# A change to a kernel

A Trainium2 kernel in raw Bass. Each change is traced through the code before it is run; then its result is given, and at the end why.

## The inputs

From the reference program:

~~~python
kernel_name = 'mk_recurrent_d1_jaxref_r4_60df3b'
~~~

The reference program's inputs, by name, type and shape:

~~~text
L0_attn_x: float32 [8, 512, 256]
L0_attn_w_q: float32 [256, 256]
L0_attn_w_k: float32 [256, 256]
L0_attn_w_v: float32 [256, 256]
L0_ffn_wqkv: float32 [2, 256, 1536]
L0_ffn_q_scale: float32 [2, 64]
L0_ffn_k_scale: float32 [2, 64]
L0_ffn_wo: float32 [2, 512, 256]
L0_ffn_ln_g: float32 [2, 256]
L0_ffn_ln_b: float32 [2, 256]
L0_ffn_w1: float32 [2, 256, 1364]
L0_ffn_b1: float32 [2, 1364]
L0_ffn_w2: float32 [2, 682, 256]
L0_ffn_b2: float32 [2, 256]
~~~

## The kernel

This version passes the check below. Parts that the changes do not touch are left out, as marked.

~~~python
import math
from contextlib import ExitStack
import numpy as np
import concourse.bass as bass
from concourse import mybir
ALU = mybir.AluOpType
ACT = mybir.ActivationFunctionType
AX = mybir.AxisListType
F32 = mybir.dt.float32
F32R = mybir.dt.float32r
BF16 = mybir.dt.bfloat16
P = 128
B, N, D = 8, 512, 256
TT = N // P
KD = D // P
HEADS, DH = 8, 64
INNER = HEADS * DH
HID = int(D * 4 * 2 / 3)
HFULL = HID // P
HREM = HID - HFULL * P
HT = HFULL + 1
HACT = HT - 2
W1T = 2 * HFULL + 1
GATE0 = 64
# ... lines 25 to 43 left out
def along(ap, n):
    return ap.unsqueeze(2).broadcast_to([ap.shape[0], ap.shape[1], n])
def up32(n):
    return (n + 31) // 32 * 32
class Weights:
    def __init__(self, ctx, nc, io):
        def sb(name, shape, dt=F32):
            return ctx.enter_context(nc.sbuf_tensor("w_" + name, shape, dt))
        self.io = io
        self.wq_hi = sb("wq_hi", [P, KD, 3 * INNER], F32R)
        self.wq_lo = sb("wq_lo", [P, KD, 3 * INNER], F32R)
        self.w1_hi = sb("w1_hi", [P, KD, W1T * P], F32R)
        self.w1_lo = sb("w1_lo", [P, KD, W1T * P], F32R)
# ... lines 57 to 60 left out
        self.w2_hi = sb("w2_hi", [P, HT, D], F32R)
        place = up32(nc.sbuf_base)
        self.w2_lo = sb("w2_lo", [P, HT, D], F32R)
        self.w2_raw = nc.alloc_sbuf_tensor_at("w_w2_raw", [P, HT, D], F32, offset=place)
        self.gcol = sb("g", [P, LAYERS, KD])
        self.bcol = sb("b", [P, LAYERS, KD])
        self.b1col = sb("b1", [P, LAYERS, W1T])
        self.b2col = sb("b2", [P, LAYERS, KD])
        self.cosT = sb("cos", [P, LAYERS, TT, 2, DH])
        self.sinT = sb("sin", [P, LAYERS, TT, 2, DH])
        self.maskT = sb("mask", [P, 2 * P], BF16)
        names = ("wq_in0 wq_in1 w1_in small tabs w1pad w2pad wo_in wo_hi wo_lo w2_in w2_hi w2_lo b1pad wq_hi wq_lo w1_hi w1_lo").split()
        self.S = {n: ctx.enter_context(nc.semaphore("w_" + n)) for n in names}
    def load_wqkv(self, sp, layer, stage):
        for k in range(KD):
            sp.dma_start(stage[:, k, :], self.io["wqkv"][layer, k * P:(k + 1) * P]).then_inc(self.S[f"wq_in{k}"], 16)
    def load_w1(self, sp, layer, stage):
        w1 = self.io["w1"][layer].rearrange("(k p) n -> p k n", p=P)
        sp.wait_ge(self.S["w1pad"], layer + 1)
        for s in range(2):
            sp.dma_start(stage[:, :, s * HFULL * P:(s + 1) * HFULL * P], w1[:, :, s * HID:s * HID + HFULL * P]).then_inc(self.S["w1_in"], 16)
            c = 2 * HFULL * P + s * GATE0
            sp.dma_start(stage[:, :, c:c + HREM], w1[:, :, s * HID + HFULL * P:(s + 1) * HID]).then_inc(self.S["w1_in"], 16)
    def load_wo(self, sp, layer):
# ... lines 85 to 91 stand in the diff
        sp.wait_ge(self.S["b1pad"], 1)
        for l in range(LAYERS):
            sp.dma_start(self.cosT[:, l], io["fcos"]).then_inc(small, 16)
            sp.dma_start(self.sinT[:, l], io["fsin"]).then_inc(small, 16)
            for j, n in enumerate(("q_scale", "k_scale")):
                row = io[n][l:l + 1, :]
                sp.dma_start(scl[:, l, j, :], row.broadcast_to([P, DH])).then_inc(small, 16)
                for s in range(2):
                    sp.dma_start(scls[:, l, j, s * DH // 2:(s + 1) * DH // 2],
                                 row[:, (1 - s) * DH // 2:(2 - s) * DH // 2].broadcast_to([P, DH // 2])).then_inc(small, 16)
            for dst, n in ((self.gcol, "ln_g"), (self.bcol, "ln_b"), (self.b2col, "b2")):
                sp.dma_start(dst[:, l, :], io[n][l].rearrange("(k p) -> p k", p=P), allow_slow_non_contiguous=True).then_inc(small, 16)
            b1 = io["b1"][l]
            for s in range(2):
                full = b1[s * HID:s * HID + HFULL * P].rearrange("(j p) -> p j", p=P)
                sp.dma_start(self.b1col[:, l, s * HFULL:(s + 1) * HFULL], full, allow_slow_non_contiguous=True).then_inc(small, 16)
                rest = b1[s * HID + HFULL * P:(s + 1) * HID].rearrange("(p j) -> p j", j=1)
                sp.dma_start(self.b1col[s * GATE0:s * GATE0 + HREM, l, 2 * HFULL:W1T], rest, allow_slow_non_contiguous=True).then_inc(small, 16)
    SMALL = 16 * (1 + LAYERS * (2 + 2 * 3 + 3 + 4))
    def high_wqkv(self, act, layer, stage, c):
        for k in range(KD):
            act.wait_ge(self.S[f"wq_in{k}"], 16 * (layer + 1))
        cols = slice(c * INNER, (c + 1) * INNER)
        act.activation(self.wq_hi[:, :, cols], stage[:, :, cols], ACT.Copy).then_inc(self.S["wq_hi"], 1)
    def high_w1(self, act, layer, stage, k):
        act.wait_ge(self.S["w1_in"], 64 * (layer + 1))
        act.activation(self.w1_hi[:, k, :], stage[:, k, :], ACT.Copy).then_inc(self.S["w1_hi"], 1)
    def low_wqkv(self, dve, layer, stage, c):
        dve.wait_ge(self.S["wq_hi"], 3 * layer + c + 1)
        cols = slice(c * INNER, (c + 1) * INNER)
        dve.tensor_tensor(self.wq_lo[:, :, cols], stage[:, :, cols], self.wq_hi[:, :, cols].bitcast(F32), ALU.subtract).then_inc(self.S["wq_lo"], 1)
    def low_w1(self, dve, layer, stage, k):
        dve.wait_ge(self.S["w1_hi"], KD * layer + k + 1)
        dve.tensor_tensor(self.w1_lo[:, k, :], stage[:, k, :], self.w1_hi[:, k, :].bitcast(F32), ALU.subtract).then_inc(self.S["w1_lo"], 1)
    def high_wo(self, act, layer):
        act.wait_ge(self.S["wo_in"], 16 * (layer + 1))
        act.activation(self.wo_hi[:, :, :], self.wo_raw[:, :, :], ACT.Copy).then_inc(self.S["wo_hi"], 1)
# ... lines 129 to 146 stand in the diff
            place = up32(nc.sbuf_base)
            return place, ctx.enter_context(nc.sbuf_tensor("l_" + name, shape, dt))
        def pb(name, n=1):
            return ctx.enter_context(nc.psum_tensor("l_" + name, [P, 512 * n], F32))
        self.att_at, self.att = sb("att", [P, 2, B * TT * D])
        self.ffn_at, self.ffn = sb("ffn", [P, 6, N])
        self.u_hi_at, self.u_hi = sb("u_hi", [P, HT, N], F32R)
        self.u_lo_at, self.u_lo = sb("u_lo", [P, HT, N], F32R)
        self.ring = [pb("ring0"), pb("ring1")]
# ... lines 156 to 162 stand in the diff
class Places:
    def __init__(self, nc, start, size):
        self.nc, self.next, self.end = nc, start, start + size
    def sb(self, name, shape, dt=F32):
        t = self.nc.alloc_sbuf_tensor_at(name, shape, dt, offset=self.next)
        self.next += math.prod(shape[1:]) * (2 if dt == BF16 else 4)
        assert self.next <= self.end
        return t
def attention_programs(nc, ctx, io, W, C, xT, ident, identb, ones, epsc, first_high, first_low, first_projection,
                       first_squares, first_inverse, first_zeros, first_rotation):
    def small(name, shape, dt=F32):
        return ctx.enter_context(nc.sbuf_tensor(name, shape, dt))
    def sem(name):
        return ctx.enter_context(nc.semaphore("a_" + name))
    QKW = 2 * D
    front = Places(nc, C.att_at, 2 * B * TT * D * 4)
    whi = front.sb("aw_hi", [P, KD, 3 * D], F32R)
    wlo = front.sb("aw_lo", [P, KD, 3 * D], F32R)
    tables = front.sb("a_tables", [P, 3 * TT * D])
# ... lines 182 to 189 left out
    stage1 = nc.alloc_sbuf_tensor_at("aw_stage1", [P, KD, W1T * P], F32, offset=place)
    wraw = stage_q[:, 0, :].rearrange("p (k n) -> p k n", k=3 * KD)
    rot = front.sb("a_rot", [P, TT, QKW])
    back = Places(nc, C.ffn_at, 6 * N * 4)
# ... lines 194 to 197 left out
    back = Places(nc, C.u_hi_at, HT * N * 4)
    Pr = back.sb("a_p", [P, TT, N])
    V = back.sb("a_v", [P, TT, D])
    back = Places(nc, C.u_lo_at, HT * N * 4)
# ... lines 202 to 211 left out
    ring = C.ring
    psS = (C.psS[:, 0:512], C.psS[:, 512:1024])
    psP = (C.psF[:, 0:512], C.psF[:, 512:1024])
    psT, psO = C.psP[:, 0:512], C.psP[:, 512:1024]
# ... lines 216 to 220 left out
    S = {n: sem(n) for n in names}
    S["proj_sb"], S["o_sb"], S["out_dma"] = C.a_proj, C.a_out, C.a_dma
    x_v = io["x"].rearrange("b (t p) d -> b p t d", p=P)
    s_v = io["s"].rearrange("b (t p) d -> b p t d", p=P)
# ... lines 225 to 238 left out
    def sync(sp):
        sp.dma_start(x_in[:, :, :], x_v[0]).then_inc(S["x_in0"], 16)
        for j, w in enumerate(("wq", "wk", "wv")):
            if j == 0:
                sp.dma_start(ident[:, :], io["ident"]).then_inc(S["id_in"], 16)
            sp.dma_start(wraw[:, KD * j:KD * (j + 1), :], io[w].rearrange("(k p) d -> p k d", p=P)).then_inc(S[f"w_in{j}"], 16)
        sp.dma_start(cosT[:, :, :], io["acos"]).then_inc(S["c_in"], 16)
        sp.dma_start(sinT[:, :, :], io["asin"]).then_inc(S["c_in"], 16)
        sp.dma_start(maskT[:, :], io["amask"]).then_inc(S["c_in"], 16)
# ... lines 248 to 267 left out
    def gpsimd(pool):
        pool.wait_ge(S["c_in"], 48)
        def layer_tables():
            pool.wait_ge(WS["small"], W.SMALL)
            for l in range(LAYERS):
                for tab, s in ((W.cosT, scl), (W.sinT, scls)):
                    rows = tab[:, l].rearrange("p t j d -> p t (j d)")
                    pool.tensor_tensor(rows, rows, s[:, l].rearrange("p j d -> p (j d)").unsqueeze(1).broadcast_to([P, TT, 2 * DH]), ALU.mult).then_inc(WS["tabs"], 1)
        def step(i, front, back):
            if front:
                for t in range(TT):
# ... lines 279 to 282 left out
                    tab = sinT[:, t, :].rearrange("p (c s) -> p c s", s=2).unsqueeze(1).broadcast_to([P, 2, D // 2, 2])
                    pool.tensor_tensor(dst[:, :, :, 0], src[:, :, :, 1], tab[:, :, :, 0], ALU.mult).then_inc(S["t2_done"], 1)
                    pool.tensor_tensor(dst[:, :, :, 1], src[:, :, :, 0], tab[:, :, :, 1], ALU.mult).then_inc(S["t2_done"], 1)
            if isinstance(i, int) and B - 3 <= i < B:
                pool.wait_ge(S["rot_done"], TT * (i + 1))
            if isinstance(i, int) and i == B - 3:
# ... lines 289 to 291 left out
                pool.memset(stage1[:, :, 2 * HFULL * P:], 0.0).then_inc(WS["w1pad"], 1)
# ... lines 293 to 301 left out
    def scalar(act):
        act.preload_act_table_set(NLE)
        def proj(i, t):
            n = TILES * i + t
            ge(act, S["proj_ps"], n + 1)
            if t < TT:
                ge(act, S["rot_done"], TT * i + t - 1)
                act.activation(raw[:, t % 2, :], ring[t % 2][:, :], ACT.Copy).then_inc(S["proj_sb"], 1)
            else:
                act.activation(V[:, t - TT, :], ring[t % 2][:, 0:D], ACT.Copy).then_inc(S["proj_sb"], 1)
        def norm(i):
            ge(act, S["agg"], i + 1)
            act.activation(lnv[:, :], mv[:, :, 1], ACT.Ln, bias=epsc[:, 0:1]).then_inc(S["lnv"], 1)
            ge(act, S["lnv"], i + 1)
            act.activation(rstd[:, :], lnv[:, :], ACT.Exp, scale=-0.5).then_inc(S["rstd"], 1)
        def high(i):
            ge(act, S["xT_ps"], i + 1)
            for k in (1, 0):
                act.activation(hhi[:, k, :], ring[k][:, :], ACT.Copy).then_inc(S["xT_hi"], 1)
        def copy_x(i):
            ge(act, S["xT_lo"], KD * i + 1)
            act.activation(xT[:, bass.ds(i, 1), X1:X1 + N], ring[1][:, :].unsqueeze(1), ACT.Copy).then_inc(S["xT_sb"], 1)
        def softmax(i, t):
            w = (t + 1) * P
            ge(act, S["m_bias"], TT * (i - 1) + t + 1)
            act.activation(Pr[:, t, 0:w], psS[t % 2][:, 0:w], ACT.Exp, bias=nb[:, t:t + 1],
                           accum_out=sums[:, t:t + 1]).then_inc(S["exp_done"], 1)
        def out(i, t, bank=psO):
# ... lines 330 to 333 left out
            act.activation(O[:, t, :], bank[:, 0:D], ACT.Copy, scale=rinv[:, t:t + 1]).then_inc(S["o_sb"], 1)
        def qk_evac(i, t):
            ge(act, S["qkT_ps"], TT * i + t + 1)
            act.activation(QK[:, :, t * P:(t + 1) * P], qkT_bank[t % 2][:, :].rearrange("p (a c) -> p a c", c=P), ACT.Copy).then_inc(S["qkT_sb"], 1)
# ... lines 338 to 403 left out
        for j in range(3):
            act.wait_ge(S["w_tr"], j + 1)
            act.activation(whi[:, :, j * D:(j + 1) * D], w_bank[j][:, :].rearrange("p (k o) -> p k o", k=KD), ACT.Copy,
                           scale=w_scale[j]).then_inc(S["w_hi"], 1)
        pipeline(act, step)
    def vector(dve):
# ... lines 410 to 412 left out
        dve.memset(W.b1col[:, :, :], 0.0).then_inc(WS["b1pad"], 1)
        dve.memset(W.w2_raw[:, HFULL, :], 0.0).then_inc(WS["w2pad"], 1)
# ... lines 415 to 426 left out
        def normal(i):
            ge(dve, S["rstd"], i + 1)
            for t in range(TT):
                last = dve.tensor_scalar(xn[:, t, :], x_in[:, t, :], mv[:, t, 0:1], rstd[:, t:t + 1], ALU.subtract, ALU.mult)
            last.then_inc(S["xn"], 1)
        def low(i):
            ge(dve, S["xT_ps"], i + 1)
            for k in (1, 0):
                ge(dve, S["xT_hi"], KD * i + KD - k)
                dve.tensor_tensor(hlo[:, k, :], ring[k][:, :], hhi[:, k, :].bitcast(F32), ALU.subtract).then_inc(S["xT_lo"], 1)
            dve.tensor_copy(xT[:, bass.ds(i, 1), 0:N], ring[0][:, :].unsqueeze(1)).then_inc(S["xT_sb"], 1)
        def rotate(i, t, between=None):
            ge(dve, S["proj_sb"], TILES * i + t + 1)
            r = rot[:, t, :].rearrange("p (q d) -> p q d", q=2)
            tab = cosT[:, t, :].unsqueeze(1).broadcast_to([P, 2, D])
            dve.tensor_tensor(r, raw[:, t % 2, :].rearrange("p (q d) -> p q d", q=2), tab, ALU.mult).then_inc(S["t1_done"], 1)
# ... lines 443 to 446 left out
            dve.tensor_tensor(rot[:, t, :], rot[:, t, :], t2[:, t % 2, :], ALU.add).then_inc(S["rot_done"], 1)
# ... lines 448 to 458 left out
        def step(i, front, back):
            if back:
                maxima(i, 0)
            if front:
                low(i)
# ... lines 464 to 502 left out
        for j in range(3):
            dve.wait_ge(S["w_hi"], j + 1)
            part = slice(j * D, (j + 1) * D)
            dve.scalar_tensor_tensor(out=wlo[:, :, part], in0=w_bank[j][:, :].rearrange("p (k o) -> p k o", k=KD), scalar=w_scale[j],
                                     in1=whi[:, :, part].bitcast(F32), op0=ALU.mult, op1=ALU.subtract).then_inc(S["w_lo"], 1)
        dve.wait_ge(S["c_in"], 48)
        pipeline(dve, step)
    def tensor(pe):
# ... lines 511 to 525 left out
        def project(i, t):
            c0, w = (0, QKW) if t < TT else (QKW, D)
            tok = slice((t % TT) * P, (t % TT + 1) * P)
# ... lines 529 to 564 left out
        def values(i, t, bank=psO):
            ge(pe, S["pT_sb"], TT * (i - 1) + t + 1)
            ge(pe, S["proj_sb"], TILES * i)
            if t and bank is psO:
# ... lines 569 to 619 left out
def layers_programs(nc, ctx, io, W, C, xT, ident, identb, ones, epsc):
    def sb(name, shape, dt=F32):
        return ctx.enter_context(nc.sbuf_tensor("l_" + name, shape, dt))
    def sem(name):
        return ctx.enter_context(nc.semaphore("l_" + name))
    QKW = 2 * INNER
    wq_hi, wq_lo, w1_hi, w1_lo = W.wq_hi, W.wq_lo, W.w1_hi, W.w1_lo
    b1col, b2col = W.b1col, W.b2col
    cosT, sinT, maskT = W.cosT, W.sinT, W.maskT
    att_place, att = C.att_at, C.att
    def part(half, quarter, quarters=1):
        return att[:, half, quarter * 2 * QKW:(quarter + quarters) * 2 * QKW]
# ... lines 632 to 646 left out
    place, ffn_buf = C.ffn_at, C.ffn
    stage1 = ffn_buf[:, :, :].rearrange("p a b -> p (a b)")[:, 0:KD * W1T * P].rearrange("p (k n) -> p k n", k=KD)
# ... lines 649 to 652 left out
    fhi, flo = (nc.alloc_sbuf_tensor_at("l_" + n, [P, KD, N], F32R, offset=place + 4 * a * N) for n, a in (("fhi", 2), ("flo", 4)))
    U_hi, U_lo = C.u_hi, C.u_lo
    between_units = [place[:, c * N:(c + 1) * N] for place in (probs[:, 1], probs[:, 0], rot[:, TT - 1]) for c in range(2)]
    def low_done(u, j):
        return (S["u_lo"], HFULL * u + j + 1) if j < HFULL else (S["u_lo_last"], u + 1)
    def high_done(i, j):
        return (S["u_hi"], HACT * (i - 1) + j + 1) if j < HACT else (S["u_hi_end"], (HT - HACT) * (i - 1) + j - HACT + 1)
    def gate_of(j, attn):
        return between_units[j] if attn else at_end[:, j % 4, :]
    QT = part(1, 2).rearrange("p (b c) -> p b c", b=INNER // P)
    stage = att[:, 1, 3 * QKW:3 * QKW + KD * 3 * INNER].rearrange("p (k n) -> p k n", k=KD)
    KT = part(0, 2).rearrange("p (b c) -> p b c", b=INNER // P)
    V = part(0, 3).rearrange("p (t c) -> p t c", t=TT)
    nb = sb("nb", [P, 4, TT])
    spare = sb("spare", [P, UNITS])
    sums = sb("sums", [P, 4, TT])
    rinv = sb("rinv", [P, 4, TT])
    ring, psS, psP, psF = C.ring, C.psS, C.psP, C.psF
    scores_of = (psS, psF)
# ... lines 672 to 678 stand in the diff
             "f_hi f_lo w1_ps gelu_done u_done u_hi u_hi_end u_lo u_lo_last w2_ps x_ffn y_ps silu_done prod_done sum_done out_done").split()
    S = {n: sem(n) for n in names}
    WS = W.S
    xs = att[:, :, :].rearrange("p j (b t d) -> p j b t d", b=B, t=TT)
    xs_in = [sem(f"xs_in{b}") for b in range(B)]
    y_of = (psP[:, N:2 * N], psS[:, N:2 * N])
    def columns_of(u):
        return slice(384, 896) if u % 2 else slice(0, 384)
    def pipeline(e, step):
        step(0, 0, None)
        with e.Fori(1, B - 1) as i:
            step(i, 0, 0)
        step(B - 1, 0, 0, True)
        step(B, 1, 0)
        with e.Fori(B + 1, 2 * B) as i:
            step(i, 1, 1)
        step(2 * B, None, 1)
    def chunk(pe, i, t, c, fresh=None):
        m, of = 0, 3 * t + c - 4
        if fresh is not None:
# ... lines 699 to 724 left out
    def copy_v(act, i, t):
        ge(act, S["proj_ps"], 3 * (TT * i + t) + 3)
        act.activation(V[:, t, :], proj_of[(3 * t + 2) % 4], ACT.Copy).then_inc(S["v_sb"], 1)
    def turn_half(dve, i, t, l, j):
# ... lines 729 to 732 left out
        bank, own = proj_of[(3 * t + j) % 4], slice(j * INNER, (j + 1) * INNER)
        dve.tensor_tensor(heads_of(rot[:, t, own], HEADS), heads_of(bank, HEADS),
                          cosT[:, l, t, j, :].unsqueeze(1).broadcast_to([P, HEADS, DH]), ALU.mult)
# ... lines 736 to 738 left out
        for s in range(2):
            last = dve.tensor_tensor(dst[:, :, s, :], src[:, :, 1 - s, :], tab[:, s, :].unsqueeze(1).broadcast_to([P, HEADS, DH // 2]), ALU.mult)
        last.then_inc(S["turned"], 1)
    def sum_squares_of(dve, i, t):
        n = TT * i + t
        dve.tensor_reduce(ssq[:, t, 0, :], sq[t % 2].rearrange("p (h d) -> p h d", d=DH), AX.X, ALU.add).then_inc(S["ssq_done"], 1)
        ge(dve, S["ssq_done"], n + 1)
        dve.tensor_reduce(lnq[:, t, :], ssq[:, t].rearrange("p a c -> p c a"), AX.X, ALU.max).then_inc(S["clamped"], 1)
    def turned_of(t, attn_alone):
        return psF if attn_alone and t % 2 else psS
    def first_high(act):
        act.activation(hhi[:, :, :], h_view(xT, 0), ACT.Copy).then_inc(S["h_hi"], 1)
    def first_low(pool):
        ge(pool, S["h_hi"], 1)
        pool.tensor_tensor(hlo[:, :, :], h_view(xT, 0), hhi[:, :, :].bitcast(F32), ALU.subtract).then_inc(S["h_lo"], 1)
    def first_squares(act, c):
        if c < 2:
            square_of(act, 0, 0, c)
        else:
            copy_v(act, 0, 0)
# ... lines 759 to 765 stand in the diff
        if j:
            sum_squares_of(dve, 0, 0)
    def first_projection(pe, c):
        pe.wait_ge(C.a_proj, 2 * TT * B)
        chunk(pe, 0, 0, c, 0)
    def sync(sp):
        sp.wait_ge(S["s_ps"], UNITS * B)
        W.load_wqkv(sp, 1, stage)
        sp.wait_ge(S["wo_ps"], B)
        W.load_wo(sp, 1)
        W.load_w1(sp, 1, stage1)
        sp.wait_ge(S["w2_ps"], KD * B)
        W.load_w2(sp, 1)
        sp.wait_ge(S["wo_ps"], LAYERS * B)
        for b in range(B):
            for j, n in enumerate(("x", "s")):
                sp.dma_start(xs[:, j, b], io[n][b].rearrange("(t p) d -> p t d", p=P)).then_inc(xs_in[b], 16)
        for b in range(B):
            out = io["out"][b].rearrange("(t p) d -> p t d", p=P)
            ge(sp, S["sum_done"], b + 1)
            if b < B - 1:
                sp.dma_start(out, xs[:, 0, b]).then_inc(S["out_done"], 16)
            else:
                sp.dma_start(out[:, :, 0:P], xs[:, 0, b, :, 0:P]).then_inc(S["out_done"], 16)
                ge(sp, S["sum_done"], B + 1)
                sp.dma_start(out[:, :, P:], xs[:, 0, b, :, P:]).then_inc(S["out_done"], 16)
        sp.wait_ge(S["out_done"], 16 * (B + 1))
    def gpsimd(pool):
        def add(i, t):
            n = TT * i + t + 1
            ge(pool, S["turned"], 2 * n)
            pool.tensor_tensor(rot[:, t, :], rot[:, t, :], t2[t % 2], ALU.add).then_inc(S["added"], 1)
        def scale(i, t):
            n = TT * i + t + 1
            ge(pool, S["added"], n)
            ge(pool, S["rn_done"], n)
            r = heads_of(rot[:, t, :], 2 * HEADS)
            pool.tensor_tensor(r, r, along(rn[:, t, :], DH), ALU.mult).then_inc(S["rot_done"], 1)
        def low(b, n):
# ... lines 805 to 811 stand in the diff
            attn, ffn = la is not None, lf is not None
            wide = attn and ffn and la == lf
            def low_f():
                for k in range(KD):
                    ge(pool, S["affine_done"], KD * (i - 1) + k + 1)
                    last = pool.tensor_tensor(flo[:, k, :], dF[:, k], fhi[:, k, :].bitcast(F32), ALU.subtract)
                last.then_inc(S["f_lo"], 1)
            if attn and not ffn:
                for t in range(TT):
                    add(i, t)
                    scale(i, t)
            if attn and ffn:
                add(i, 0)
                add(i, 1)
                scale(i, 0)
                scale(i, 1)
                low_f()
                add(i, 2)
                add(i, 3)
                scale(i, 2)
                scale(i, 3)
            if attn:
                low((i + 1) % B, i + 2)
            if attn and ffn:
                for j in range(HFULL):
                    u_low(i, j, attn)
            if attn:
                for u in range(UNITS):
# ... lines 840 to 842 left out
                    if u % 2:
                        pr = Pr[place].rearrange("p (g c) -> p g c", g=4)
                        pool.tensor_tensor(pr, pr, along(inv, 2 * P), ALU.mult).then_inc(S["p_done"], 1)
                    else:
                        pr = Pr[place].rearrange("p (h c) -> p h c", h=2)
                        inv = inv.rearrange("p (h t) -> p h t", h=2)
                        pool.tensor_tensor(pr[:, :, P:2 * P], pr[:, :, P:2 * P], inv[:, :, 0:1].broadcast_to([P, 2, P]), ALU.mult)
                        pool.tensor_tensor(pr[:, :, 2 * P:], pr[:, :, 2 * P:], inv[:, :, 1:2].broadcast_to([P, 2, 2 * P]), ALU.mult).then_inc(S["p_done"], 1)
        pipeline(pool, step)
    def scalar(act):
        def evacuate(i, t, inverse=True):
            square_of(act, i, t, 0)
            if t and inverse:
                inverse_norm(act, i, t - 1)
            square_of(act, i, t, 1)
            copy_v(act, i, t)
        def high(b, n):
            ge(act, S["proj_ps"], 3 * TT * (n - 1))
            act.activation(hhi[:, :, :], h_view(xT, b), ACT.Copy).then_inc(S["h_hi"], 1)
        def q_evac(i, t, alone=False):
            ge(act, S["qT_ps"], TT * i + t + 1)
            act.activation(QT[:, :, t * P:(t + 1) * P], turned_of(t, alone)[:, 0:512].rearrange("p (a c) -> p a c", c=P), ACT.Copy).then_inc(S["qT_sb"], 1)
        def gelu(i, j, l, attn):
            u = i - 1
            ge(act, S["w1_ps"], HT * u + j + 1)
            if j >= 4 and not attn:
                ge(act, *low_done(u, j - 4))
            gate = hidden_of[j % 2][0]
# ... lines 871 to 880 stand in the diff
            ge(act, S["pT_ps"], UNITS * i + u + 1)
            cols = columns_of(u)
            act.activation(PT[:, 0, cols], psP[:, 0:cols.stop - cols.start], ACT.Copy).then_inc(S["pT_sb0"], 1)
        def silu(n):
            b, c = n // KD, n % KD
            ge(act, S["y_ps"], n + 1)
            act.activation(xT[:, b, c * X1:c * X1 + N], y_of[n % 2], ACT.Silu).then_inc(S["silu_done"], 1)
        def o_evac(i, pair):
            ge(act, S["o_ps"], PAIRS * i + pair + 1)
            act.activation(OT_hi[:, pair, :], ring[pair % 2][:, :], ACT.Copy).then_inc(S["o_hi"], 1)
        def softmax(i, u, ffn, wide):
            place = place_of(u, wide)
            ge(act, S["pT_ps"], UNITS * i + u - (3 if wide else 2))
            if ffn and u == 0:
                ge(act, *low_done(i - 1, 3))
            ps = scores_of[u % 2]
            for g in range(4):
                c0 = P if u % 2 == 0 and g % 2 == 0 else 0
                if g % 2 == 0:
                    ge(act, S["m_bias"], 2 * (UNITS * i + u) + g // 2 + 1)
                last = act.activation(Pr[place][:, g * 2 * P + c0:(g + 1) * 2 * P], ps[:, g * 2 * P + c0:(g + 1) * 2 * P], ACT.Exp,
                                      bias=nb[:, place, g:g + 1], scale=-1.0, accum_out=sums[:, place, g:g + 1])
            last.then_inc(S["exp_done"], 1)
        def step(i, la, lf, last=False):
            attn, ffn = la is not None, lf is not None
# ... lines 906 to 910 left out
            def inverse_deviation():
                ge(act, S["var_ps"], i)
                act.activation(rstdF[:, :], psF[:, N:2 * N], ACT.Ln, bias=epsc[:, 0:1]).then_inc(S["lnF_done"], 1)
                ge(act, S["lnF_done"], i)
                act.activation(psF[:, 0:N], rstdF[:, :], ACT.Exp, scale=-0.5).then_inc(S["rstdF_done"], 1)
            def high_f():
                ge(act, S["hn_done"], i)
                for k in range(KD):
                    last = act.activation(fhi[:, k, :], dF[:, k], ACT.Identity, scale=W.gcol[:, lf, k:k + 1], bias=W.bcol[:, lf, k:k + 1])
                last.then_inc(S["f_hi"], 1)
            def affine(k):
                act.activation(dF[:, k], dF[:, k], ACT.Identity, scale=W.gcol[:, lf, k:k + 1], bias=W.bcol[:, lf, k:k + 1]).then_inc(S["affine_done"], 1)
            if not attn:
# ... lines 924 to 936 left out
                for j in range(HT):
# ... lines 938 to 940 left out
                u_high(i, HT - 1, attn)
# ... lines 942 to 972 left out
            for j in range(HT):
# ... lines 974 to 998 left out
                        W.high_w1(act, 1, stage1, u - UNITS)
                    if last and u == UNITS + 3:
                        for c in range(3):
                            W.high_wqkv(act, 1, stage, c)
                if turn:
                    W.high_w2(act, 1)
        pipeline(act, step)
    def vector(dve):
        def rotate(i, t, l, between=None):
            for j in range(2):
                turn_half(dve, i, t, l, j)
            if between:
                between()
            sum_squares_of(dve, i, t)
        def gated(i, j, l, attn):
            ge(dve, S["gelu_done"], HT * (i - 1) + j + 1)
            gate, value = hidden_of[j % 2]
            u = gate_of(j, attn)
            if j < HFULL:
# ... lines 1018 to 1033 stand in the diff
            dve.scalar_tensor_tensor(out=xk, in0=down_of[c].unsqueeze(1), scalar=b2col[:, l, c:c + 1], in1=xk,
                                     op0=ALU.add, op1=ALU.add).then_inc(S["x_ffn"], 1)
        def combine(b, few=slice(0, KD)):
            n = b + few.start + 1
            ge(dve, S["silu_done"], KD * b + few.stop)
            ge(dve, xs_in[b], 32)
            g = xT[:, b, 0:2 * X1].rearrange("p (k c) -> p k c", k=KD)[:, few, 0:N].rearrange("p k (t d) -> p k t d", t=TT)
            x, s = (xs[:, j, b].rearrange("p t (k d) -> p k t d", k=KD)[:, few] for j in range(2))
            dve.tensor_tensor(g, g, s, ALU.mult).then_inc(S["prod_done"], 1)
            ge(dve, S["prod_done"], n)
            dve.tensor_tensor(x, g, x, ALU.add).then_inc(S["sum_done"], 1)
        def least_of(i, u, wide):
            ps = scores_of[u % 2]
            ge(dve, S["s_ps"], UNITS * i + u + 1)
            dve.memset(spare[:, u:u + 1], 0.0)
            for g in range(4):
                c0 = P if u % 2 == 0 and g % 2 == 0 else 0
                block = ps[:, g * 2 * P + c0:(g + 1) * 2 * P]
                last = dve.tensor_tensor_reduce(out=block, in0=block, in1=maskT[:, c0:2 * P], scale=1.0, scalar=3e38, op0=ALU.add, op1=ALU.min,
                                         accum_out=nb[:, place_of(u, wide), g:g + 1])
# ... lines 1054 to 1063 left out
        def o_low(i, pair):
            ge(dve, S["o_hi"], PAIRS * i + pair + 1)
            dve.tensor_tensor(OT_lo[:, pair, :], ring[pair % 2][:, :], OT_hi[:, pair, :].bitcast(F32), ALU.subtract).then_inc(S["o_lo"], 1)
# ... lines 1067 to 1069 left out
        def step(i, la, lf, last=False):
            attn, ffn = la is not None, lf is not None
            turn = attn and ffn and la != lf
            wide = attn and ffn and not turn
            def less_mean():
                ge(dve, S["h_ready"], i)
                ge(dve, S["mean_ps"], i)
                for k in range(KD):
                    last = dve.tensor_tensor(dF[:, k], dF[:, k], psF[:, 0:N], ALU.subtract)
                last.then_inc(S["d_done"], 1)
            def sum_squares():
                ge(dve, S["sqF_done"], i)
                dve.tensor_tensor(sqF[:, 0, :], sqF[:, 0, :], sqF[:, 1, :], ALU.add).then_inc(S["sq_sum"], 1)
            def normalize():
                ge(dve, S["rstdF_done"], i)
                ge(dve, S["d_done"], i)
                for k in range(KD):
                    last = dve.tensor_tensor(dF[:, k], dF[:, k], psF[:, 0:N], ALU.mult)
                last.then_inc(S["hn_done"], 1)
            if not attn:
# ... lines 1090 to 1095 left out
                dve.tensor_tensor(flo[:, :, :], dF, fhi[:, :, :].bitcast(F32), ALU.subtract).then_inc(S["f_lo"], 1)
# ... lines 1097 to 1100 left out
                for j in range(1, HT):
# ... lines 1102 to 1105 left out
                u_low(i, HT - 1, attn)
                add_ffn(i, 0, lf)
                combine(6)
                combine(7, slice(0, 1))
                add_ffn(i, 1, lf)
                combine(7, slice(1, 2))
# ... lines 1112 to 1122 left out
            for j in range(HT):
# ... lines 1124 to 1131 left out
            if turn:
                ge(dve, S["u_done"], HT * i)
                dve.memset(stage1[:, :, 2 * HFULL * P:], 0.0).then_inc(WS["w1pad"], 1)
            if attn:
                for u in range(UNITS + 3):
                    if u < UNITS and (ffn or u):
                        least_of(i, u, wide)
                    if u == 1 and ffn:
                        u_high(i, HT - 1, attn)
                    if 1 <= u <= UNITS:
                        inverse_sum(i, u - 1, wide)
                    if u == 2 and ffn:
                        u_low(i, HT - 1, attn)
                    if u == 5 and ffn:
                        add_ffn(i, 0, lf)
                    if u >= 3:
                        p_evac(i, u - 3)
                    if u in (7, 9):
                        o_low(i, (u - 7) // 2)
                    if turn and u == 5:
                        W.low_wo(dve, 1)
            if attn:
                o_low(i, PAIRS - 2)
            if ffn:
                add_ffn(i, 1, lf)
            if attn:
# ... lines 1158 to 1166 stand in the diff
            if turn:
                for k in range(KD):
                    W.low_w1(dve, 1, stage1, k)
            if attn:
                ge(dve, S["wo_ps"], i + 1)
                for k in range(KD):
                    xk = xT[:, bass.ds(i - B * la, 1), k * X1:k * X1 + N]
                    dve.tensor_tensor(xk, xk, psF[:, k * N:(k + 1) * N].unsqueeze(1), ALU.add).then_inc(S["x_attn"], 1)
                ge(dve, S["x_attn"], KD * (i + 1))
                h = h_view(xT, i - B * la)
                dve.tensor_tensor(rstdF[:, :].unsqueeze(1), h[:, 0:1, :], h[:, 1:2, :], ALU.add).then_inc(S["h_sum"], 1)
                dve.tensor_scalar(dF, h, 1.0, None, ALU.mult).then_inc(S["h_ready"], 1)
            if turn:
                W.low_w2(dve, 1)
        pipeline(dve, step)
    def tensor(pe):
        def project(i, t, fresh=None):
            for c in range(3):
                chunk(pe, i, t, c, fresh)
# ... lines 1186 to 1191 left out
        def hidden(i, j, attn, parts=("hi", "lo"), ahead=None):
            u = i - 1
            if j == 1 and attn:
                ge(pe, S["turned"], 2 * TT * (i + 1))
                ge(pe, S["v_sb"], TT * (i + 1))
            if j >= 2:
                ge(pe, S["u_done"], HT * u + j - 1)
            terms = [(k, w, fhi) for k in range(KD) for w in (w1_hi, w1_lo)] + [(k, w1_hi, flo) for k in range(KD)]
            tiles = ((HFULL + j, 0), (j, 1)) if j < HFULL else ((2 * HFULL, 0),)
            for wanted in parts:
                ge(pe, S["f_lo" if wanted == "lo" else "f_hi"], i)
                for tile, bank in tiles:
                    for n, (k, w, a) in enumerate(terms):
                        if ahead is not None and n == 3 * KD - 1:
                            score_operands(i, ahead)
                        if (a is flo) == (wanted == "lo"):
                            last = pe.matmul(hidden_of[j % 2][bank], w[:, k, tile * P:(tile + 1) * P], a[:, k, :],
                                             start=(n == 0), stop=(n == 3 * KD - 1))
            if "lo" in parts:
                last.then_inc(S["w1_ps"], 1)
        def down(i, c, tiles, ahead=None):
# ... lines 1213 to 1222 stand in the diff
            n, free_after = TT * i + t, 2 if alone else 1
            for j, (there, free, done) in enumerate((("rot_done", "qT_sb", "qT_ps"), ("rot_done", "kT_sb", "kT_ps"))):
                ge(pe, S[there], n + 1)
                if t >= free_after:
                    ge(pe, S[free], n + 1 - free_after)
                for a in range(INNER // P):
                    last = pe.transpose(turned_of(t, alone)[:, j * 512 + a * P:j * 512 + (a + 1) * P],
                                        rot[:, t, j * INNER + a * P:j * INNER + (a + 1) * P], ident[:, :])
                last.then_inc(S[done], 1)
        def score_operands(i, u, tiles=TT):
            if u < 2:
                ge(pe, S["qT_sb"], TT * i + tiles)
                ge(pe, S["kT_sb"], TT * i + tiles)
            else:
                ge(pe, S["exp_done"], UNITS * i + u - 1)
        def scores(i, u, whole=0):
            pair, half = u // 2, u % 2
            ps = scores_of[u % 2]
            for tt in range(2):
                t = half * 2 + tt
                for par in range(2):
                    rows = slice(par * DH, (par + 1) * DH)
                    c = par * 512 + tt * 2 * P - (t - 1) * P
                    for part in range(1 if tt < whole else 2):
# ... lines 1247 to 1249 left out
                        last = pe.matmul(ps[part * BAND:part * BAND + n, c + k0:c + k1], QT[rows, pair, q:q + n], KT[rows, pair, k0:k1],
                                         start=True, stop=True, skip_group_check=True)
            last.then_inc(S["s_ps"], 1)
        def p_transposes(i, u, wide, ahead=None):
# ... lines 1254 to 1257 left out
            for par in range(2):
                for tt in range(2):
                    for own in (range(2) if u % 2 or tt else (1,)):
                        if ahead is not None and par and tt and own:
                            score_operands(i, ahead)
# ... lines 1263 to 1266 left out
        def values(i, pair, ffn):
# ... lines 1268 to 1275 left out
            for t in range(TT):
                w = 2 * P if t < TT - 1 else P
                for par in range(2):
                    rows, h = slice(par * DH, (par + 1) * DH), 2 * pair + par
                    last = pe.matmul(ring[pair % 2][rows, t * P:t * P + w], V[:, t, h * DH:(h + 1) * DH], PT[:, par, t * 2 * P:t * 2 * P + w],
# ... lines 1281 to 1289 left out
        def output(i, pairs):
            for a in pairs:
                ge(pe, S["o_lo"], PAIRS * i + a + 1)
                for c in range(KD):
                    for m, (w, o) in enumerate(((W.wo_hi, OT_hi), (W.wo_hi, OT_lo), (W.wo_lo, OT_hi))):
# ... lines 1295 to 1298 left out
        def step(i, la, lf, last=False):
            attn, ffn = la is not None, lf is not None
            turn = attn and ffn and la != lf
            wide = attn and ffn and not turn
            if not attn:
# ... lines 1304 to 1311 left out
                for j in range(HT):
                    hidden(i, j, attn)
                ge(pe, S["x_attn"], KD * i)
                down(i, 0, range(HT))
                down(i, 1, range(0, 3))
                turned_back(14)
                down(i, 1, range(3, HT))
# ... lines 1319 to 1322 left out
            if attn and not ffn:
                pe.wait_ge(C.a_out, TT * B - 1)
# ... lines 1325 to 1335 left out
            for j in range(HT):
                if ffn and j == 0:
                    hidden(i, j, attn, ("hi",))
                elif ffn:
                    hidden(i, j, attn, ahead=0 if attn and j == HT - 1 else None)
# ... lines 1341 to 1343 left out
                if not ffn and j == 0:
                    pe.wait_ge(C.a_out, TT * B)
# ... lines 1346 to 1349 left out
            if attn and ffn:
                scores(i, 0)
                ge(pe, S["u_done"], HT * (i - 1) + HFULL)
# ... lines 1353 to 1356 left out
            if ffn:
                ge(pe, S["x_attn"], KD * i)
                pe.wait_ge(WS["w2_lo"], lf + 1)
                down(i, 0, range(0, 4), ahead=2 if attn else None)
            if attn:
                for u in range(2, UNITS + 3):
# ... lines 1363 to 1366 left out
                    if ffn and u == 2:
                        down(i, 0, range(4, 5), ahead=3)
# ... lines 1369 to 1372 left out
                    if ffn and u == 4:
                        down(i, 0, range(5, HT), ahead=5)
# ... lines 1375 to 1379 left out
                    if ffn and u == UNITS + 1:
                        down(i, 1, range(5, HT))
# ... lines 1382 to 1387 left out
def build(nc, io):
    with ExitStack() as ctx:
# ... lines 1390 to 1394 left out
        W = Weights(ctx, nc, io)
        C = Shared(ctx, nc)
        layers, lead = layers_programs(nc, ctx, io, W, C, xT, ident, identb, ones, epsc)
        attention = attention_programs(nc, ctx, io, W, C, xT, ident, identb, ones, epsc, *lead)
# ... lines 1399 to 1419 left out
def shape_constants():
# ... lines 1421 to 1428 left out
    half = np.arange(0, DH, 2, dtype=f)
    inv = (f(1.0) / np.power(f(10000.0), half / f(DH))).astype(f)
    fr = pos[:, None] * inv[None, :]
    fr = np.concatenate([fr, fr], axis=-1)
    base = (half + f(0.4 * DH)) / f(1.4 * DH)
# ... lines 1434 to 1440 left out
    def rows(a):
# ... lines 1442 to 1445 left out
    amask = np.concatenate([np.zeros((P, N - P), f), own], axis=1)
    prev, own = (np.where(a < 0, f(1e30), f(0)) for a in (prev, own))
    fmask = np.concatenate([prev, own], axis=1)
    return dict(acos=rows(acos), asin=rows(asin), fcos=rows(fcos), fsin=rows(fsin), amask=amask, fmask=fmask, ident=np.eye(P, dtype=f))
NAMES = dict(x="L0_attn_x", wq="L0_attn_w_q", wk="L0_attn_w_k", wv="L0_attn_w_v", wqkv="L0_ffn_wqkv", q_scale="L0_ffn_q_scale",
             k_scale="L0_ffn_k_scale", wo="L0_ffn_wo", ln_g="L0_ffn_ln_g", ln_b="L0_ffn_ln_b", w1="L0_ffn_w1", b1="L0_ffn_b1",
             w2="L0_ffn_w2", b2="L0_ffn_b2")
def kernel(**inputs):
# ... lines 1454 to 1458 left out
    arrays, io = {}, {}
# ... lines 1460 to 1463 left out
    for key, a in arrays.items():
        io[key[3:]] = nc.dram_tensor(key, a.shape, mybir.dt.from_np(a.dtype), kind="ExternalInput").ap()
    io["s"] = nc.dram_tensor("scratch_s", (B, N, D), F32, kind="Internal").ap()
    io["out"] = nc.dram_tensor("out_dram", (B, N, D), F32, kind="ExternalOutput").ap()
    build(nc, io)
    r = _run(nc, [arrays], core_ids=[0])
    return r.results[0]["out_dram"]
~~~

## The check

Each version is built for the chip and then run in the instruction-level simulator with its race detector on. The run must end, and the outputs must be finite and agree with the reference within bounds. A version can fail by a data race, a semaphore race, a deadlock, NaN or inf, wrong values, a read of memory that it has not written, or a refusal by the build. The simulator fills memory that was never written with NaN and refuses most reads of bytes that still belong to an earlier tile.

## Change 1, to the kernel above

~~~diff
--- before.py
+++ after.py
@@ -85,7 +85,8 @@
         sp.dma_start(self.wo_raw[:, :, :], self.io["wo"][layer].rearrange("(k p) n -> p k n", p=P)).then_inc(self.S["wo_in"], 16)
     def load_w2(self, sp, layer):
         sp.dma_start(self.w2_raw[:, 0:HFULL, :], self.io["w2"][layer, 0:HFULL * P].rearrange("(k p) n -> p k n", p=P)).then_inc(self.S["w2_in"], 16)
-        sp.dma_start(self.w2_raw[0:HREM, HFULL, :], self.io["w2"][layer, HFULL * P:HID]).then_inc(self.S["w2_in"], 16)
+        for p0 in (0, GATE0):
+            sp.dma_start(self.w2_raw[p0:p0 + HREM, HFULL, :], self.io["w2"][layer, HFULL * P:HID]).then_inc(self.S["w2_in"], 16)
     def load_small(self, sp, scl, scls):
         io, small = self.io, self.S["small"]
         sp.dma_start(self.maskT[:, :], io["fmask"]).then_inc(small, 16)
@@ -129,18 +130,12 @@
     def low_wo(self, dve, layer):
         dve.wait_ge(self.S["wo_hi"], layer + 1)
         dve.tensor_tensor(self.wo_lo[:, :, :], self.wo_raw[:, :, :], self.wo_hi[:, :, :].bitcast(F32), ALU.subtract).then_inc(self.S["wo_lo"], 1)
-    def w2_parts(self, layer):
-        return ((slice(0, P), slice(0, HT)),) if layer == 0 else ((slice(0, P), slice(0, HFULL)), (slice(0, HREM), slice(HFULL, HT)))
     def high_w2(self, act, layer):
-        act.wait_ge(self.S["w2_in"], 32 * (layer + 1))
-        for r, k in self.w2_parts(layer):
-            last = act.activation(self.w2_hi[r, k, :], self.w2_raw[r, k, :], ACT.Copy)
-        last.then_inc(self.S["w2_hi"], 1)
+        act.wait_ge(self.S["w2_in"], 48 * (layer + 1))
+        act.activation(self.w2_hi[:, :, :], self.w2_raw[:, :, :], ACT.Copy).then_inc(self.S["w2_hi"], 1)
     def low_w2(self, dve, layer):
         dve.wait_ge(self.S["w2_hi"], layer + 1)
-        for r, k in self.w2_parts(layer):
-            last = dve.tensor_tensor(self.w2_lo[r, k, :], self.w2_raw[r, k, :], self.w2_hi[r, k, :].bitcast(F32), ALU.subtract)
-        last.then_inc(self.S["w2_lo"], 1)
+        dve.tensor_tensor(self.w2_lo[:, :, :], self.w2_raw[:, :, :], self.w2_hi[:, :, :].bitcast(F32), ALU.subtract).then_inc(self.S["w2_lo"], 1)
 class Shared:
     def __init__(self, ctx, nc):
         def sb(name, shape, dt=F32):
@@ -156,7 +151,6 @@
         self.psS = pb("psS", 2)
         self.psP = pb("psP", 2)
         self.psF = pb("psF", 2)
-        self.zero = sb("zero", [P, 1])[1]
         self.a_proj = ctx.enter_context(nc.semaphore("a_proj_sb"))
         self.a_out = ctx.enter_context(nc.semaphore("a_o_sb"))
         self.a_dma = ctx.enter_context(nc.semaphore("a_out_dma"))
@@ -672,7 +666,7 @@
     down_of = (ring[1][:, :], psS[:, 0:N])
     proj_of = (ring[0][:, :], ring[1][:, :], psP[:, 0:N], psP[:, N:2 * N])
     hidden_of = ((psF[:, 0:N], psF[:, N:2 * N]), (ring[0][:, :], ring[1][:, :]))
-    names = ("zeros h_ready "
+    names = ("h_ready "
              "h_hi h_lo proj_ps v_sb sq_done ssq_done turned added rot_done clamped lnq_done rn_done "
              "qT_ps qT_sb kT_ps kT_sb s_ps m_bias exp_done rinv_done p_done pT_ps "
              "pT_sb0 pT_sb1 o_ps o_hi o_lo wo_ps x_attn h_sum mean_ps d_done sqF_done sq_sum var_ps lnF_done rstdF_done hn_done affine_done "
@@ -759,7 +753,6 @@
     def first_inverse(act):
         inverse_norm(act, 0, 0)
     def first_zeros(dve):
-        dve.memset(C.zero[:, :], 0.0).then_inc(S["zeros"], 1)
         dve.memset(ssq[:, :, 1, :], 1e-24)
     def first_rotation(dve, j):
         turn_half(dve, 0, 0, 0, j)
@@ -805,7 +798,7 @@
             ge(pool, S["h_hi"], n)
             pool.tensor_tensor(hlo[:, :, :], h_view(xT, b), hhi[:, :, :].bitcast(F32), ALU.subtract).then_inc(S["h_lo"], 1)
         def u_low(i, j, attn):
-            rows = P if j < HFULL else HREM
+            rows = P if j < HFULL else GATE0
             ge(pool, *high_done(i, j))
             pool.tensor_tensor(U_lo[0:rows, j, :], gate_of(j, attn)[0:rows, :], U_hi[0:rows, j, :].bitcast(F32), ALU.subtract).then_inc(low_done(0, j)[0], 1)
         def step(i, la, lf, last=False):
@@ -871,10 +864,9 @@
             if j < HFULL:
                 act.activation(gate_of(j, attn), gate, ACT.Gelu, bias=b1col[:, l, HFULL + j:HFULL + j + 1]).then_inc(S["gelu_done"], 1)
             else:
-                act.activation(gate_of(j, attn)[0:HREM, :], gate[GATE0:GATE0 + HREM, :], ACT.Gelu,
-                               bias=b1col[GATE0:GATE0 + HREM, l, 2 * HFULL:W1T]).then_inc(S["gelu_done"], 1)
+                act.activation(gate_of(j, attn)[0:GATE0, :], gate[GATE0:P, :], ACT.Gelu, bias=b1col[GATE0:P, l, 2 * HFULL:W1T]).then_inc(S["gelu_done"], 1)
         def u_high(i, j, attn):
-            rows = P if j < HFULL else HREM
+            rows = P if j < HFULL else GATE0
             ge(act, S["u_done"], HT * (i - 1) + j + 1)
             act.activation(U_hi[0:rows, j, :], gate_of(j, attn)[0:rows, :], ACT.Copy).then_inc(high_done(i, j)[0], 1)
         def p_evac(i, u):
@@ -1018,16 +1010,17 @@
                 dve.scalar_tensor_tensor(out=u, in0=value, scalar=b1col[:, l, j:j + 1], in1=u,
                                          op0=ALU.add, op1=ALU.mult).then_inc(S["u_done"], 1)
             else:
-                dve.scalar_tensor_tensor(out=u[0:HREM, :], in0=gate[0:HREM, :], scalar=b1col[0:HREM, l, 2 * HFULL:W1T],
-                                         in1=u[0:HREM, :], op0=ALU.add, op1=ALU.mult).then_inc(S["u_done"], 1)
+                dve.scalar_tensor_tensor(out=u[0:GATE0, :], in0=gate[0:GATE0, :], scalar=b1col[0:GATE0, l, 2 * HFULL:W1T],
+                                         in1=u[0:GATE0, :], op0=ALU.add, op1=ALU.mult).then_inc(S["u_done"], 1)
         def u_high(i, j, attn):
-            rows = P if j < HFULL else HREM
+            rows = P if j < HFULL else GATE0
             ge(dve, S["u_done"], HT * (i - 1) + j + 1)
             dve.tensor_copy(U_hi[0:rows, j, :], gate_of(j, attn)[0:rows, :]).then_inc(high_done(i, j)[0], 1)
         def u_low(i, j, attn):
-            rows = P if j < HFULL else HREM
+            rows = P if j < HFULL else GATE0
             ge(dve, *high_done(i, j))
-            dve.tensor_tensor(U_lo[0:rows, j, :], gate_of(j, attn)[0:rows, :], U_hi[0:rows, j, :].bitcast(F32), ALU.subtract).then_inc(low_done(0, j)[0], 1)
+            low = U_lo[:, j, :] if j < HFULL else U_hi[GATE0:P, j, :]
+            dve.tensor_tensor(low, gate_of(j, attn)[0:rows, :], U_hi[0:rows, j, :].bitcast(F32), ALU.subtract).then_inc(low_done(0, j)[0], 1)
         def add_ffn(i, c, l):
             ge(dve, S["w2_ps"], KD * (i - 1) + c + 1)
             xk = xT[:, bass.ds(i - 1 - B * l, 1), c * X1:c * X1 + N]
@@ -1158,9 +1151,6 @@
                 o_low(i, PAIRS - 1)
             if attn and not ffn:
                 dve.wait_ge(C.a_dma, 16 * (B + 1))
-                dve.wait_ge(S["zeros"], 1)
-                for half in (U_hi, U_lo):
-                    dve.tensor_copy(half[:, HFULL, :], C.zero[:, :].broadcast_to([P, N]))
             if last:
                 for c in range(3):
                     W.low_wqkv(dve, 1, stage, c)
@@ -1213,10 +1203,11 @@
             for k in tiles:
                 if c == 0:
                     ge(pe, *low_done(i - 1, k))
-                for m, (w, u) in enumerate(((W.w2_hi, U_hi), (W.w2_hi, U_lo), (W.w2_lo, U_hi))):
-                    if ahead is not None and k == tiles[-1] and m == 2:
+                terms = ((W.w2_hi, U_hi), (W.w2_lo, U_hi)) if k == HFULL else ((W.w2_hi, U_hi), (W.w2_hi, U_lo), (W.w2_lo, U_hi))
+                for m, (w, u) in enumerate(terms):
+                    if ahead is not None and k == tiles[-1] and m == len(terms) - 1:
                         score_operands(i, ahead)
-                    last = pe.matmul(down_of[c], w[:, k, c * P:(c + 1) * P], u[:, k, :], start=(k == 0 and m == 0), stop=(k == HT - 1 and m == 2))
+                    last = pe.matmul(down_of[c], w[:, k, c * P:(c + 1) * P], u[:, k, :], start=(k == 0 and m == 0), stop=(k == HFULL and m == 1))
             if HT - 1 in tiles:
                 last.then_inc(S["w2_ps"], 1)
         def transposes(i, t, alone=False):
~~~

### Trace

1. The diff in order, with HID = 682, HFULL = 5, HREM = 42, HT = 6, W1T = 11.
 - `load_w2`: the 42-row tail goes to partitions 0:42 and 64:106 of `w2_raw[:, 5]`, three DMAs on `w2_in`.
 - `high_w2`/`low_w2`: `w2_parts` goes, one full-tile instruction each, wait 48*(layer+1).
 - `Shared.zero`, semaphore `zeros` and its memset are removed.
 - Pool `u_low`: tail rows 42 become 64.
 - Act `gelu` and `u_high`: tail on 64 rows.
 - Vector `gated`, `u_high`: tail on 64 rows; `u_low` tail writes `U_hi[64:128, 5]`.
 - Vector step: the wait on `zeros` and the two zero copies go; the `a_dma` wait stays.
 - `down`: tile 5 uses two terms, both against `U_hi`; stop and `ahead` conditions change.

2. Counts on `w2_in`. Does 48 match? Layer 0 has one DMA for tiles 0..4 and two for the tail: 3*16 = 48. Layer 1 reaches 96 and the wait is 48*2. The layer 1 loads follow `sp.wait_ge(S["w2_ps"], KD * B)`, which cannot hold before `down` has run with layer 0 weights, so they cannot help fill the first 48. Only the full count is awaited. The two tail targets are disjoint partitions.

3. Padding rows of the w2 tail, 42..63 and 106..127. Layer 0: `dve.memset(W.w2_raw[:, HFULL, :], 0.0)` clears all 128 rows and signals `w2pad`. The line where SP waits for that is left out; the old tail DMA wrote memory under the same memset, and the second copy is issued immediately after the first in the same helper. Is layer 1 still clean, with the full-tile form? `w2_raw` is allocated at `place`, the address of `w2_lo`. Layer 0's `low_w2` writes 0 - 0 = 0 into the padding in place. The layer 1 DMAs touch only rows 0:42 and 64:106. The padding stays zero, and the full `high_w2` and `low_w2` produce zero again.

4. New writes to padding in layer 1: can they race with PE reads of layer 0's `w2_hi` and `w2_lo`? The chain is `w2_ps` 16, SP, DMA, `w2_in` 96, Act `high_w2`, `w2_hi`, vector `low_w2`. Both new writes are after all layer 0 `down` matmuls. PE waits `w2_lo` lf+1 before the first layer 1 `down`. Ordered.

5. What is in PSUM rows 42..63 and 106..127 for j = 5? `hidden` with j = 5 uses tile 10 into bank 0 of `hidden_of[1]`, `ring[0]`, all 128 output rows. The stage columns 1280:1408 are memset by Pool for layer 0 and by vector at the turn for layer 1; DMAs fill 42 columns at 1280 and 42 at 1344. The remaining w1 columns are therefore zero in both halves, and those PSUM rows are 0. `b1col` is memset entirely, then loaded only at rows 0:42 and 64:106 of its last column, so the bias there is 0.

6. Values of the widened tail. Gelu of 0 + 0 is 0 into gate rows 42..63; `gated` makes (0 + 0)*0 = 0; `u_high` gives 0; `u_low` gives 0 in rows 106..127. Rows 0:64 of `U_hi[:, 5]` come from `u_high` and rows 64:128 from `u_low`, so all 128 partitions are written each trip without the old zero fill. No NaN source remains in tile 5 on the first trip.

7. Does any tail call reach Pool, whose `u_low` still writes `U_lo`? Pool's only calls are `for j in range(HFULL)`, j = 0..4. Vector calls `u_low(i, HT - 1, attn)` both in the overlapped step at u == 2 and in the ffn-only step. `U_lo[:, 5]` has no reader left, because `terms` for k == HFULL names only `U_hi`.

8. Operand legality. Vector `u_low` tail: in0 gate rows start 0, in1 `U_hi` rows start 0, output starts 64, 64 partitions each. Both SBUF inputs start in one quadrant, so the hang condition on the Trainium skill's VectorE page is not met. Shapes are [64, 512] throughout, and the output is disjoint from in1. `gelu` reads PSUM 64:128 with bias 64:128 and writes 0:64, the same start partitions as before. `gated` reads PSUM 0:64 with scalar 0:64 and in1 0:64. The quadrants touched are the same as for 42 rows: 0 and 1, or 2 and 3.

9. Ordering into `down`. For c = 0, k = 5 PE waits `low_done(i - 1, 5)` = `(u_lo_last, i)`. That increment is on the instruction writing rows 64:128, which waited `high_done(i, 5)` = `(u_hi_end, 2(i-1)+2)`. Trip 1: values 1 and 2; trip 8: 8 and 16; trip 16: 16 and 32. Both halves are ready. c = 1 follows on the same PE queue.

10. WAR on rows 64:128: could trip i+1's `u_low` overwrite while `down(i, 1, range(5, HT))` reads? It follows `u_high` of trip i+1, which waits `u_done` 6i+6, and that follows `w1_ps` from hidden matmuls issued after that `down`. MATMULs complete in program order by the Trainium skill's TensorE page. Closed, including the boundary between layers.

11. First trip against the attention phase. `Pr` takes 2048 words and `V` 1024 at `u_hi_at`, so tile 5 (words 2560..3071) lies over `V` t = 2, 3. The removed copies wrote it after `dve.wait_ge(C.a_dma, 16 * (B + 1))`. That wait stays in vector's step 0, and `u_high` and `u_low` for the tail run on vector in step 1 behind it. The removed `zeros` wait guarded only the removed source. The `ssq` memset never relied on it: `zeros` was incremented before that memset, and `sum_squares_of` has its own `ssq_done` wait.

12. Gate buffers with 22 more rows. In overlapped steps j = 5 uses `rot[:, 3]` second half; the `rot` accesses on the printed lines cover all partitions and were already conflicting with rows 0:42, so the order had to exist. In the ffn-only trip, slot 5 % 4 = 1 is guarded by `low_done(u, 1)`, whose reader covered 128 rows.

13. Accumulation group. k = 0 m = 0 starts; k = 5 m = 1 is the last term and has stop = True. `ahead` fires at m = 2 for tiles ending at 3 or 4, and m = 1 for `range(5, HT)`, once each. `w2_ps` still gets one increment per c. The sum for the tail is w2_hi*(hi + lo) + w2_lo*(hi + lo), the old three products plus a tiny fourth, because the w2 rows are duplicated at 64:106.

14. Forecast: the riskiest new access is the vector write to `U_hi[64:128, 5]`. Its readers are held by `u_lo_last`, its first write is held behind `a_dma`, and its padding is zero by the w1 and b1 memsets. The unseen SP wait on `w2pad` and any unseen use of `zeros` remain the only doubts. A pass is expected.

Verdict before the run: it passes the check (chance of passing: 92 in 100).

### Result

The version read memory that it had not written, or went out of bounds.

~~~text
RuntimeError: Attempt to read data for sbuf tensor w_w2_raw_50 (id: 20) accessed memory that's potentially conflicting with
  - w_w2_lo (line 51, 
~~~

## Trying a fix

The message, cut after `(line 51, `, refuses a read of `w_w2_raw` because some bytes belong to `w_w2_lo`; `w2_raw` is placed at `place`, the address of `w2_lo`. Layer 0's `low_w2` writes all of `w2_lo`. Layer 1's DMAs then write `w2_raw` tiles 0 to 4 and, in tile 5, only rows 0:42 and 64:106. The change makes `high_w2` read `w2_raw[:, :, :]` in both layers, so layer 1 also reads rows 42:64 and 106:128, last written under the other name. Step 3 proves those bytes zero but not that they may be read as `w2_raw`. `low_w2` repeats the read. The repair must read only DMA-written rows in layer 1. The padding of `w2_hi` and `w2_lo` stays zero from layer 0. A new memset would instead need ordering before both tail DMAs.

~~~diff
--- before.py
+++ after.py
@@ -131,10 +131,19 @@
         dve.wait_ge(self.S["wo_hi"], layer + 1)
         dve.tensor_tensor(self.wo_lo[:, :, :], self.wo_raw[:, :, :], self.wo_hi[:, :, :].bitcast(F32), ALU.subtract).then_inc(self.S["wo_lo"], 1)
+    def w2_parts(self, layer):
+        if layer == 0:
+            return ((slice(0, P), slice(0, HT)),)
+        tail = slice(HFULL, HT)
+        return ((slice(0, P), slice(0, HFULL)), (slice(0, HREM), tail), (slice(GATE0, GATE0 + HREM), tail))
     def high_w2(self, act, layer):
         act.wait_ge(self.S["w2_in"], 48 * (layer + 1))
-        act.activation(self.w2_hi[:, :, :], self.w2_raw[:, :, :], ACT.Copy).then_inc(self.S["w2_hi"], 1)
+        for r, k in self.w2_parts(layer):
+            last = act.activation(self.w2_hi[r, k, :], self.w2_raw[r, k, :], ACT.Copy)
+        last.then_inc(self.S["w2_hi"], 1)
     def low_w2(self, dve, layer):
         dve.wait_ge(self.S["w2_hi"], layer + 1)
-        dve.tensor_tensor(self.w2_lo[:, :, :], self.w2_raw[:, :, :], self.w2_hi[:, :, :].bitcast(F32), ALU.subtract).then_inc(self.S["w2_lo"], 1)
+        for r, k in self.w2_parts(layer):
+            last = dve.tensor_tensor(self.w2_lo[r, k, :], self.w2_raw[r, k, :], self.w2_hi[r, k, :].bitcast(F32), ALU.subtract)
+        last.then_inc(self.S["w2_lo"], 1)
 class Shared:
     def __init__(self, ctx, nc):
~~~

Layer 1 now reads `w2_raw` only where its three DMAs wrote, and PE reads `w2_lo` padding that layer 0 wrote under that name. Each helper still increments once, on its last instruction, so the waits keep their counts, and `w2_in` still reaches 48 and 96. No space is added. The new slices start at partition 0 or 64, the same for every operand. The remaining risk is a hidden second fault in the layer 1 trips or the ffn-only trip; a pass is likely. Chance of passing: 91 in 100.

The patched version passed the check.

The run confirms that reading only the rows the DMAs wrote satisfies the check; it does not show different values on a chip, where the patched version was not run. By the code the skipped bytes were zeros already, so the patch quiets the ownership refusal and adds no wait. It gives up the single full-tile instruction for layer 1 in `high_w2` and `low_w2`, now three each. Which of the two loops was needed was not tested alone.

## Why change 1 failed

The rule that decides the case comes from the check: most reads of bytes that still belong to another tile are refused, whatever value they hold. Before the change the removed `w2_parts` protected these lines: the full tile in layer 0, after the memset under the name `w2_raw`, and in layer 1 only the rows that the DMAs had rewritten.

By the code the refused bytes hold 0 - 0 = 0, written before the reads: the order runs through `w2_lo`, `w2_ps` and `w2_in` to `high_w2`, and through `w2_hi` to `low_w2`, so a chip would likely compute the same values (not run).

The trace in hindsight. Step 3 went wrong. It closed with "The padding stays zero, and the full `high_w2` and `low_w2` produce zero again." It assumed that correct bytes make a legal read and did not ask under which name they were last written. The deleted special case for layer 1 was the clue to ask.

Step 14 ranked the write to `U_hi[64:128, 5]` as the riskiest access, while the widened layer 1 read was. It also called the left-out wait on `w2pad` and a left-out use of `zeros` the only doubts, and the refused read was neither. Step 12 closed the gate rows of the overlapped steps on existing conflicts with rows 0:42, an inference and not a quoted wait. The counts of 48 and 96 in step 2 and the two halves of `U_hi` in steps 6 and 9 stand, and the patched version keeps both.

To carry over. When a change widens a read of a tensor that shares its address with another, list for each pass which rows were last written under the name being read. For most reads, zeros left there through the other name do not satisfy this check.
